# A change to a kernel

A Trainium2 kernel in Tile. Each change is traced through the code before it is run; then its result is given, and at the end why.

## The inputs

From the reference program:

~~~python
kernel_name = 'mk_gps_d1_gnn_r16_1fc262'
~~~

The reference program's inputs, by name, type and shape:

~~~text
x: float32 [3125, 256]
src: int32 [100000]
dst: int32 [100000]
L0_gnn_theta_w: float32 [256, 256]
L0_gnn_theta_b: float32 [256]
L0_gnn_phi_w: float32 [256, 256]
L0_gnn_phi_b: float32 [256]
L0_mix_w_qkv: float32 [1536, 256]
L0_mix_w_out: float32 [256, 512]
L0_mix_b_out: float32 [256]
L0_ffn_Wr: float32 [256, 8]
L0_ffn_br: float32 [8]
L0_ffn_ln_g: float32 [8, 256]
L0_ffn_ln_b: float32 [8, 256]
L0_ffn_W1: float32 [8, 256, 1024]
L0_ffn_b1: float32 [8, 1024]
L0_ffn_W2: float32 [8, 1024, 256]
L0_ffn_b2: float32 [8, 256]
~~~

## The kernel

This version passes the check below. Parts that the changes do not touch are left out, as marked.

~~~python
from contextlib import ExitStack
import concourse.bass as bass
import concourse.tile as tile
from concourse import mybir
from concourse._compat import with_exitstack
from concourse.masks import make_identity
F32 = mybir.dt.float32
BF16 = mybir.dt.bfloat16
I32 = mybir.dt.int32
I16 = mybir.dt.int16
U32 = mybir.dt.uint32
AF = mybir.ActivationFunctionType
OP = mybir.AluOpType
AX = mybir.AxisListType
PSUM = bass.MemoryType.PSUM
DRAM = bass.MemoryType.DRAM
P = 128
N = 3125
NT = 25
NP = NT * P
TAIL = N - (NT - 1) * P
D = 256
NE = 100000
T = 782
EP = P * T
HEADS, DH = 8, 64
INNER = HEADS * DH
E = 8
H = 1024
FC = H // P
SM = 4 + FC
EPS = 1e-5
NEG = -1.0e38
GROUPS = ((12, 25), (6, 12), (1, 6), (0, 1))
STEPS = (240, 161, 228, 153)
CAPS = (512, 256, 256)
G = len(GROUPS)
# ... lines 38 to 44 stand in the diff
@with_exitstack
def gps_layer(ctx: ExitStack, tc: tile.TileContext, x, src, dst, thetaT, phiT, gbias, wq, wkvT,
              woT, bout, wr, br, small, w1, w2, b2, out):
# ... lines 48 to 53 stand in the diff
    ahead = []
    def behind(now):
        for a in now:
            for b in ahead:
                tc.add_manual_dep(a.ins, b.ins.name, mybir.DependencyInfo(
                    mybir.DependencyClass.NoSync, mybir.DependencyReason.DATA), reason="issue order")
        ahead[:] = now
        issued.extend(now)
    def gather(to, table, index):
        got = nc.gpsimd.indirect_dma_start(out=to, out_offset=None, in_=table, in_offset=row_index(index))
        behind([got])
    def scatter(*rows):
        put = []
        for table, index, of in rows:
            put.append(nc.gpsimd.indirect_dma_start(out=table, out_offset=row_index(index), in_=of, in_offset=None))
            for b in put[:-1]:
                tc.declare_no_dep(put[-1].ins, b.ins, reason="distinct rows")
        behind(put)
    b_d = dram.tile([NP, D], F32, name="b_d")
    s_d = dram.tile([EP + 1, D], F32, name="s_d")
    c_d = dram.tile([NP + P, D], F32, name="c_d")
    xs_d = [dram.tile([E * cap + 2 * P * (GROUPS[g][1] - GROUPS[g][0]), D], F32, name=f"xs_d{g}")
            for g, cap in enumerate(CAPS)]
    ys_d = [dram.tile([E * cap + 1, D], F32, name=f"ys_d{g}") for g, cap in enumerate(CAPS)]
    ident = keep.tile([P, P], F32, name="ident")
    make_identity(nc, ident)
    win = ExitStack()
    wide = win.enter_context(tc.tile_pool(name="win", bufs=WN))
    mm = win.enter_context(tc.tile_pool(name="mm", bufs=2, space=PSUM))
    early = ExitStack()
    ea = early.enter_context(tc.tile_pool(name="early", bufs=1))
    apart = ea.tile([P, P], I32, name="apart")
    nc.gpsimd.iota(apart, pattern=[[1, P]], base=0, channel_multiplier=-1)
    before = keep.tile([P, P], F32, name="before")
    nc.vector.tensor_scalar(before, apart, 0.0, None, op0=OP.is_gt)
# ... lines 89 to 96 left out
    ones = keep.tile([P, P], F32, name="ones")
    nc.vector.memset(ones, 1.0)
# ... lines 99 to 112 left out
    x_sb = keep.tile([P, NT, D], F32, name="x_sb")
# ... lines 114 to 116 left out
    carry_i = keep.tile([P, G], I32, name="carry_i")
    through = keep.tile([P, G, P], F32, name="through")
    am_w = keep.tile([P, 2, 2 * D], F32, name="am_w")
    bias = keep.tile([1, 2 * D], F32, name="bias")
    wr_sb = keep.tile([P, 2, E], F32, name="wr_sb")
    br_sb = keep.tile([1, E], F32, name="br_sb")
    b2_sb = keep.tile([E, D], F32, name="b2_sb")
    sm = keep.tile([P, SM, E], F32, name="sm")
    bad = keep.tile([P, G], F32, name="bad")
# ... lines 126 to 128 left out
    full = keep.tile([P, E], F32, name="full")
# ... lines 130 to 133 left out
    def load_x():
        nc.vector.memset(x_sb[:, NT - 1, :], 0.0)
        for i0 in range(0, NT - 1, 6):
            nc.sync.dma_start(x_sb[:, i0:i0 + 6, :], x_rows[:, i0:i0 + 6, :])
        nc.sync.dma_start(x_sb[0:TAIL, NT - 1, :], x[(NT - 1) * P:N])
    def moments(pool, of, n):
        st = pool.tile([P, nc.vector.BN_STATS_DIM], F32, name=f"st{n}")
        nc.vector.bn_stats(st, of)
        mv = pool.tile([P, nc.vector.BN_AGGR_DIM], F32, name=f"mv{n}")
        nc.vector.bn_aggr(mv, st)
        return mv[:, 0:1], mv[:, 1:2]
    def normalize(to, of, mean, rs):
        nc.vector.tensor_scalar(to, of, mean, rs, op0=OP.subtract, op1=OP.mult)
    def norm_stages(work, ps, i, wb=None, b_rows=None, held=None):
        mean, var = moments(work, x_sb[:, i, :], 0)
        rs = work.tile([P, 1], F32, name="rs")
        nc.scalar.activation(rs, var, AF.Sqrt, bias=eps)
# ... lines 151 to 153 left out
        normalize(xn, x_sb[:, i, :], mean, rs)
        tr = ps.tile([P, 2, P], F32, name="tr")
        for c in range(2):
            nc.tensor.transpose(tr[:, c, :], xn[:, c * P:(c + 1) * P], ident)
        yield
        nc.scalar.copy(xnT[:, i], tr)
        yield
        if wb is not None:
            bp = ps.tile([P, D], F32, name="bp")
# ... lines 163 to 165 left out
            if i % 5 == 0:
                held["bt"] = work.tile([P, 5, D], F32, name="bt", bufs=2)
            nc.scalar.copy(held["bt"][:, i % 5, :], bp)
            if i % 5 == 4:
                nc.sync.dma_start(b_rows[:, i - 4:i + 1, :], held["bt"])
    def skewed(pieces, stages, also):
        pieces = list(pieces)
        for k in range(len(pieces) + max(ago for _, ago in stages)):
# ... lines 174 to 178 left out
    def search(pool, work, ps, flat):
        table = flat.rearrange("(r t) -> r t", t=KEYS)
        ends = work.tile([P, 2], I32, name="ends")
        with nc.allow_non_contiguous_dma(reason="one edge of each run"):
# ... lines 183 to 188 left out
        past_p = ps.tile([P, NT, 2], F32, name="past_p")
# ... lines 190 to 194 left out
        run = pool.tile([P, NT], F32, name="run")
        nc.vector.tensor_reduce(run, past_p, AX.X, OP.add)
        keys = {}
        def fetch():
            run_i = pool.tile([P, NT], I32, name="run_i")
            nc.vector.tensor_copy(run_i, run)
# ... lines 201 to 203 left out
        return run, keys, fetch
    def places(pool, ps, run, keys, bound):
        upto = pool.tile([P, NT + 1], F32, name="upto")
        nc.vector.memset(upto[:, NT:NT + 1], 0.0)
        for i in reversed(range(NT)):
            hit = pool.tile([P, KEYS], BF16, name="hit", bufs=2)
            nc.vector.tensor_scalar(hit, keys[i], node[:, i:i + 1], 0.0, op0=OP.is_ge, op1=OP.add,
                                    accum_out=upto[:, i:i + 1])
            yield 2
        nc.vector.scalar_tensor_tensor(upto[:, 0:NT], run, float(KEYS), upto[:, 0:NT], op0=OP.mult, op1=OP.add)
        next_p = ps.tile([P, NT], F32, name="mm")
# ... lines 215 to 219 left out
        nc.vector.tensor_tensor(has, has, upto[:, 0:NT], OP.mult)
        for (i0, i1), most in bound:
            nc.vector.tensor_scalar(end_i[:, i0:i1], has[:, i0:i1], float(most), None, op0=OP.min)
    def borders(pool, ps, firsts, lasts, ok):
# ... lines 224 to 230 left out
        next_p = ps.tile([P, n], F32, name="mm")
# ... lines 232 to 236 left out
        nc.vector.tensor_scalar(to, to, ok, None, op0=OP.mult)
        valid = pool.tile([P, n], F32, name="valid")
        nc.vector.tensor_scalar(valid, fl[:, 1, 0:n], 0.0, None, op0=OP.is_ge)
        nc.vector.tensor_tensor(to, to, valid, OP.mult)
        dump = pool.tile([P, 1], F32, name="dump")
        nc.vector.tensor_scalar(dump, lane, float(DUMP), None, op0=OP.add)
        nc.vector.tensor_scalar(valid, fl[:, 1, 0:n], dump, None, op0=OP.subtract)
        nc.vector.tensor_tensor(to, to, valid, OP.mult)
        nc.vector.tensor_scalar(carry_i[:, 0:n], to, dump, None, op0=OP.add)
        new = pool.tile([P, P], F32, name="new")
        rows = pool.tile([P, 2, P], F32, name="rows")
        for g in range(n):
            rows_p = ps.tile([P, 2, P], F32, name="mm")
            for k in range(2):
                nc.tensor.transpose(rows_p[:, k, :], fl[:, k, g:g + 1].to_broadcast([P, P]), ident)
            yield 2
            if g == 0:
                nc.vector.memset(new[:, 0:1], 1.0)
            else:
                nc.vector.tensor_tensor(new[:, 0:1], rows_p[:, 0, 0:1], rows[:, 1, P - 1:P], OP.not_equal)
            rows = pool.tile([P, 2, P], F32, name="rows")
            nc.vector.tensor_copy(rows, rows_p)
            nc.vector.tensor_tensor(new[:, 1:P], rows[:, 0, 1:P], rows[:, 1, 0:P - 1], OP.not_equal)
            nc.vector.tensor_tensor(through[:, g, :], rows[:, 0, :], rows[:, 1, :], OP.not_equal)
            nc.vector.tensor_tensor(through[:, g, :], through[:, g, :], new, OP.add)
            nc.vector.tensor_scalar(through[:, g, :], through[:, g, :], NEG, None, op0=OP.mult)
    def cuts(dstI, lo, hi):
        nc.vector.tensor_tensor(cut[:, lo + 1:hi], dstI[:, lo + 1:hi], dstI[:, lo:hi - 1], OP.not_equal)
        nc.vector.tensor_scalar(cut[:, lo + 1:hi], cut[:, lo + 1:hi], NEG, None, op0=OP.mult)
    def fold(g, j, t, last):
        if last is not None:
            nc.vector.scalar_tensor_tensor(g[:, j, :], last, cut[:, t:t + 1], g[:, j, :], op0=OP.add, op1=OP.max)
        return g[:, j, :]
    def carry(pool, ps, g, last, chain):
# ... lines 271 to 293 stand in the diff
        r1 = work.tile([P, D], F32, name="r1", bufs=4)
        gather(r1, table, end_i[:, i:i + 1])
        r2 = work.tile([P, D], F32, name="r2", bufs=4)
        nc.sync.dma_start(r2, c_d[i * P:(i + 1) * P, :])
        yield 2
        am = ps.tile([P, 2 * D], F32, name="am")
# ... lines 300 to 305 stand in the diff
        yield 5
        nc.vector.tensor_max(r1, r1, r2)
        nc.vector.tensor_add(r1, r1, give[:, 0:D])
        yield 1
        nc.vector.scalar_tensor_tensor(xi, r1, 0.0, xi, op0=OP.max, op1=OP.add)
        nc.vector.tensor_add(xi, xi, give[:, D:2 * D])
        yield 1
        mean, var = moments(work, xi, 1)
        rs = work.tile([P, 2], F32, name="rs1")
        nc.vector.tensor_scalar(rs[:, 0:1], var, EPS, None, op0=OP.add)
        nc.vector.reciprocal(rs[:, 1:2], rs[:, 0:1])
        nc.vector.tensor_scalar(rs[:, 1:2], rs[:, 1:2], var, EPS, op0=OP.mult, op1=OP.add)
        nc.scalar.activation(rs, rs, AF.Sqrt)
        yield 4
        nc.vector.reciprocal(rs, rs)
        xt = work.tile([P, D], F32, name="xt")
        normalize(xt, xi, mean, rs[:, 0:1])
        nc.scalar.activation(xn2[:, i, :], xt, AF.Copy, scale=rs[:, 1:2])
        yield 3
# ... lines 325 to 330 stand in the diff
        yield 2
        lg = ps.tile([P, E], F32, name="mm")
# ... lines 333 to 338 stand in the diff
        nc.vector.max(top, logit)
        nc.vector.max_index(top_i, top, logit)
    def shares(ro, i0, i1, top, top_i, made):
        nt = i1 - i0
        s0, s1 = share[:, 0, i0:i1], share[:, 1, i0:i1]
        nc.vector.tensor_sub(s1, top[:, :, 1], top[:, :, 0])
        nc.scalar.activation(s1, s1, AF.Exp)
        yield 4
        nc.vector.tensor_scalar(s0, s1, 1.0, None, op0=OP.add)
        nc.vector.reciprocal(s0, s0)
        nc.vector.tensor_mul(s1, s1, s0)
        which = ro.tile([P, nt, 2], F32, name="which")
        nc.vector.tensor_copy(which, top_i[:, :, 0:2])
        yield 1
        pick = ro.tile([P, 2, nt, E], F32, name="pick")
        for k in range(2):
            nc.vector.tensor_tensor(pick[:, k], which[:, :, k:k + 1].to_broadcast([P, nt, E]),
                                    count[:, None, :].to_broadcast([P, nt, E]), OP.is_equal)
        made.append(pick)
    def slots(ro, ps, g, pick):
        (i0, i1), cap = GROUPS[g], CAPS[g]
        nt = i1 - i0
        took = ro.tile([P, nt, E], F32, name="took")
        nc.vector.tensor_add(took, pick[:, 0], pick[:, 1])
        if i1 == NT:
            nc.vector.tensor_scalar(took[:, nt - 1, :], took[:, nt - 1, :], real, None, op0=OP.mult)
        cnt_p = ps.tile([P, 2, nt, E], F32, name="mm")
        nc.tensor.matmul(cnt_p[:, 0], before, took, start=True, stop=True)
        nc.tensor.matmul(cnt_p[:, 1], ones, took, start=True, stop=True)
# ... lines 368 to 371 left out
        for e in range(E):
            nc.vector.tensor_tensor_scan(upto[:, e, :], ones[:, 0:nt], tot[:, e, :], 0.0, op0=OP.mult, op1=OP.add)
            yield 0.25
        nc.vector.tensor_sub(upto, upto, tot)
        rank = ro.tile([P, nt, E], F32, name="rank")
        nc.vector.tensor_tensor(rank, cnt_p[:, 0], upto.rearrange("p e i -> p i e"), OP.add)
        over = ro.tile([P, nt, E], F32, name="over")
        nc.vector.tensor_scalar(over, rank, float(cap), None, op0=OP.is_ge)
        lost = ro.tile([P, nt, E], F32, name="lost")
        nc.vector.tensor_tensor(lost, over, took, OP.mult)
        nc.vector.tensor_reduce(bad[:, 1 + g:2 + g], lost.rearrange("p i e -> p (i e)"), AX.X, OP.add)
        yield 1
        base = ro.tile([P, E], F32, name="base")
        nc.vector.tensor_scalar(base, count, float(cap), None, op0=OP.mult)
        nc.vector.tensor_tensor(rank, rank, base[:, None, :].to_broadcast([P, nt, E]), OP.add)
        dump = ro.tile([P, nt], F32, name="dump2")
        nc.vector.tensor_scalar(dump, node[:, i0:i1], float(E * cap - i0 * P), None, op0=OP.add)
        away = ro.tile([P, nt, E], F32, name="away")
        nc.vector.tensor_tensor(away, dump[:, :, None].to_broadcast([P, nt, E]), rank, OP.subtract)
        nc.vector.tensor_tensor(away, away, over, OP.mult)
        nc.vector.tensor_tensor(rank, rank, away, OP.add)
        yield 1
        mine = ro.tile([P, 2, nt, E], F32, name="mine")
        nc.vector.tensor_tensor(mine, pick, rank[:, None, :, :].to_broadcast([P, 2, nt, E]), OP.mult)
        slot_f = ro.tile([P, 2, nt], F32, name="slot_f")
        nc.vector.tensor_reduce(slot_f, mine, AX.X, OP.add)
        nc.vector.tensor_scalar(from_i[:, :, i0:i1], slot_f, float(E * cap), None, op0=OP.min)
        out2 = ro.tile([P, nt], F32, name="out2")
        nc.vector.tensor_scalar(out2, slot_f[:, 1, :], float(E * cap), float(nt * P), op0=OP.is_ge, op1=OP.mult)
        nc.vector.tensor_tensor(slot_f[:, 1, :], slot_f[:, 1, :], out2, OP.add)
# ... lines 402 to 478 stand in the diff
        nc.vector.tensor_add(full, by[:, 0, :], by[:, 1, :])
        tr = mm.tile([P, 2, P], F32, name="mm")
# ... lines 481 to 515 stand in the diff
        for _ in steps:
            pass
    ET = mybir.EngineType
    by_hand = ExitStack()
    by_hand.enter_context(tc.manual_schedule(engines={ET.PE, ET.DVE, ET.Activation, ET.SP}))
    first = ExitStack()
    work = first.enter_context(tc.tile_pool(name="first", bufs=3))
    once = first.enter_context(tc.tile_pool(name="once", bufs=1))
    ps1 = first.enter_context(tc.tile_pool(name="first_p", bufs=2, space=PSUM))
    ps0 = first.enter_context(tc.tile_pool(name="past_p", bufs=1, space=PSUM))
    wb = once.tile([P, 2, D], F32, name="wb")
    nc.scalar.dma_start(am_w[:, :, 0:D], thetaT.rearrange("(c p) o -> p c o", p=P))
    nc.scalar.dma_start(wb, phiT.rearrange("(c p) o -> p c o", p=P))
    run, keys, run_keys = search(ea, once, ps0, dst)
    load_x()
    nc.vector.tensor_sub(wb, wb, am_w[:, :, 0:D])
    for g in range(G):
        nc.sync.dma_start(srcI[:, COL[g]:COL[g + 1]], rows_of(src, g))
        nc.sync.dma_start(dstI[:, COL[g]:COL[g + 1]], rows_of(dst, g))
    b_rows = b_d.rearrange("(i p) d -> p i d", p=P)
    b_held = {}
    skewed((norm_stages(work, ps1, i, wb, b_rows, b_held) for i in range(NT)), ((4, 5), (3, 4), (2, 3), (1, 2), (0, 0)), {8: run_keys})
    first.close()
    ea = early.enter_context(tc.tile_pool(name="early2", bufs=1))
    wkv = ea.tile([P, 2, 2 * INNER], F32, name="wkv")
    nc.scalar.dma_start(wkv, wkvT.rearrange("(c p) e -> p c e", p=P))
    mixp = early.enter_context(tc.tile_pool(name="mix", bufs=2))
    p1 = early.enter_context(tc.tile_pool(name="p1", bufs=1, space=PSUM))
    p2 = early.enter_context(tc.tile_pool(name="p2", bufs=2, space=PSUM))
# ... lines 545 to 549 left out
    def loads():
# ... lines 551 to 555 left out
        nc.scalar.dma_start(b2_sb, b2)
        nc.scalar.dma_start(sm, small)
# ... lines 558 to 562 left out
        nc.vector.tensor_add(bias[:, 0:D], am_b[:, D:2 * D], am_b[:, 2 * D:3 * D])
        nc.vector.tensor_copy(bias[:, D:2 * D], am_b[:, 0:D])
# ... lines 565 to 568 left out
        nc.scalar.dma_start(c_rows, low.to_broadcast([P, NT, D]))
        for g, cap in enumerate(CAPS):
            nc.scalar.dma_start(ys_d[g][E * cap:E * cap + 1, :], zero[0:1, 0, :])
            fill = xs_d[g][0:E * cap].rearrange("(e p t) d -> e p t d", p=P, e=E)
            for e in range(E):
                yield 6
                nc.scalar.dma_start(fill[e], zero.to_broadcast([P, cap // P, D]))
    def order():
        for g in range(1, G):
            cuts(dstI, COL[g], COL[g + 1])
            yield 1
        fl = ea.tile([P, 2, G + 1], F32, name="fl")
        for g in range(G):
# ... lines 582 to 585 left out
        prev_p = mm.tile([P, G], F32, name="mm")
        nc.tensor.matmul(prev_p, one_less, fl[:, 1, 1:G + 1], start=True, stop=False)
        nc.tensor.matmul(prev_p, wraps_b, fl[:, 1, 0:G], start=False, stop=True)
# ... lines 589 to 591 left out
        nc.vector.tensor_reduce(bad[:, 0:1], rises, AX.X, OP.add)
        yield 1
        flag = ea.tile([P, 2 * G], F32, name="flag")
        nc.vector.memset(flag[:, G:G + 1], 0.0)
        nc.vector.tensor_tensor(flag[:, 0:G], fl[:, 0, 0:G], prev_p, OP.is_gt)
        for g in range(1, G):
            nc.vector.tensor_scalar(flag[:, G + g:G + g + 1], fl[:, 0, g:g + 1], float(GROUPS[g - 1][0] * P), None,
                                    op0=OP.is_ge)
        rise = ea.tile([P, 1], F32, name="rise")
        nc.vector.tensor_reduce(rise, flag, AX.X, OP.add)
        nc.vector.tensor_add(bad[:, 0:1], bad[:, 0:1], rise)
        yield 1
        all_p = mm.tile([P, 1], F32, name="mm")
        nc.tensor.matmul(all_p, ones, bad[:, 0:1], start=True, stop=True)
# ... lines 606 to 608 left out
        firsts = [dstI[:, COL[g]:COL[g] + 1] for g in range(G)]
        lasts = [dstI[:, COL[g + 1] - 1:COL[g + 1]] for g in range(G)]
        yield from borders(ea, mm, firsts, lasts, ok)
        yield from places(ea, mm, run, keys, [(GROUPS[g], P * COL[g + 1]) for g in range(G)])
    dots_p = p1.tile([P, 4, P], F32, name="dots_p")
    def mixer_weights():
        wm = ea.tile([P, 2 * 2 * HEADS], F32, name="wm")
        wkv_h = wkv.rearrange("p c (h e) -> p (c h) e", e=DH)
        nc.vector.tensor_reduce(wm, wkv_h, AX.X, OP.add)
        nc.vector.tensor_scalar(wm, wm, 1.0 / DH, None, op0=OP.mult)
        nc.vector.tensor_tensor(wkv_h, wkv_h, wm[:, :, None].to_broadcast([P, 4 * HEADS, DH]), OP.subtract)
    def mixer(i):
# ... lines 621 to 629 left out
        nc.scalar.copy(vn, kv[:, 1, :])
        yield 3
        var = mixp.tile([P, 2 * HEADS], F32, name="var")
        nc.vector.tensor_reduce(var, sq, AX.X, OP.add)
        yield 2
        rs = mixp.tile([P, 2 * HEADS], F32, name="rsk")
        nc.scalar.activation(rs, var, AF.Sqrt, bias=eps, scale=1.0 / DH)
        yield 2
        nc.vector.reciprocal(rs, rs)
        both = mixp.tile([P, HEADS], F32, name="both")
        nc.vector.tensor_mul(both, rs[:, 0:HEADS], rs[:, HEADS:2 * HEADS])
        kn = mixp.tile([P, HEADS, DH], F32, name="kn")
        nc.vector.tensor_tensor(kn, kv[:, 0, :].rearrange("p (h e) -> p h e", e=DH),
                                both[:, :, None].to_broadcast([P, HEADS, DH]), OP.mult)
        yield 3
        knf = kn.rearrange("p h e -> p (h e)")
        for r in range(4):
            nc.tensor.matmul(dots_p[:, r, :], vn[:, r * P:(r + 1) * P], knf[:, r * P:(r + 1) * P],
                             start=(i == 0 and r == 0), stop=(i == NT - 1), skip_group_check=True)
    def mixer_product():
        yield 6
        dt = ea.tile([P, 4, P], F32, name="dt")
        nc.vector.memset(dt, 0.0)
        for s in range(2):
            half = slice(s * DH, (s + 1) * DH)
            nc.vector.tensor_scalar(dt[half, :, half], dots_p[half, :, half], 1.0 / N, None, op0=OP.mult)
        yield 1
        gs = ea.tile([P, 4, D], F32, name="gs")
        for r in range(4):
            gp = mm.tile([P, D], F32, name="mm")
            nc.tensor.matmul(gp, dt[:, r, :], wo_sb[:, r, :], start=True, stop=True)
            yield 2
            nc.scalar.copy(gs[:, r, :], gp)
        for c in range(2):
            mp = mm.tile([P, D], F32, name="mm")
            for r in range(4):
# ... lines 666 to 672 stand in the diff
        tasks.append([clock["now"] if at is None else at, clock["tasks"], task])
    def tick():
        while True:
            due = [t for t in tasks if t[0] <= clock["now"]]
            if not due:
                return
            one = min(due)
            before_it = len(issued)
            wait = next(one[2], None)
            if wait is None:
                tasks.remove(one)
            else:
                one[0] += wait
            clock["now"] += len(issued) - before_it
    late = ExitStack()
    at_hand = {}
    chain = []
    def open_late():
        early.close()
        for name, n in (("tok", 2), ("route", 1), ("wts", 2), ("act", 2), ("end", 4)):
# ... lines 693 to 700 stand in the diff
    both_ps = Both()
    def all_done(some):
        return not any(t[2] is one for t in tasks for one in some)
    def group(g):
        i0, i1 = GROUPS[g]
# ... lines 706 to 711 stand in the diff
        for i in range(i0, i1):
            one = token_tile(at_hand["tok"], both_ps, i, s_d[0:1 + P * COL[g + 1], :], top[:, i - i0, :],
                             top_i[:, i - i0, :])
            mine.append(one)
            start(one)
            yield PER_TILE
        while not all_done(mine):
            yield 1
        yield 1
        made = []
# ... lines 722 to 728 stand in the diff
        put = []
        for i in range(i0, i1):
            n = rows_in(i)
            for k in range(2):
                put.append((xs_d[g][:], slot_i[0:n, k, i:i + 1], xn2[0:n, i, :]))
        scatter(*put)
# ... lines 735 to 750 stand in the diff
        for k in range(2):
            gather(y[k][0:n], ys_d[g][:], from_i[0:n, k, i:i + 1])
        yield 6
        nc.vector.scalar_tensor_tensor(y[0][0:n], y[0][0:n], share[0:n, 0, i:i + 1], x_sb[0:n, i, :],
                                       op0=OP.mult, op1=OP.add)
        nc.vector.scalar_tensor_tensor(y[1][0:n], y[1][0:n], share[0:n, 1, i:i + 1], y[0][0:n],
                                       op0=OP.mult, op1=OP.add)
        nc.sync.dma_start(out[i * P:i * P + n, :], y[1][0:n])
    def starts(g):
        n = -(-STEPS[g] // W)
        at = [STEPS[g] * k // n for k in range(n + 1)]
        return [(a, b - a) for a, b in zip(at, at[1:])]
    def folding():
        for g in range(G):
            last = None
            rows = s_d[1 + P * COL[g]:1 + P * COL[g + 1], :].rearrange("(p t) d -> p t d", t=STEPS[g])
            for w, (t0, n) in enumerate(starts(g)):
                for j in range(n):
                    while clock["edges"] < COL[g] + t0 + j + LAG and clock["edges"] < T + LAG:
                        yield 1
                    last = fold(wins[g, w], j, COL[g] + t0 + j, last)
                nc.sync.dma_start(rows[:, t0:t0 + n, :], wins[g, w][:, 0:n, :])
            clock["last"] = last
            if g == 0:
                open_late()
            start(group(g))
    wins = {}
# ... lines 778 to 780 left out
    def mixers():
# ... lines 782 to 784 left out
        for i in range(NT):
            start(mixer(i))
            yield PER_MIX
        yield 12
        yield from mixer_product()
    start(mixers())
    for g in range(G):
        for w, (t0, n) in enumerate(starts(g)):
            wins[g, w] = wide.tile([P, W, D], F32, name="g")
            for j in range(n):
                t = COL[g] + t0 + j
                gather(wins[g, w][:, j, :], b_d[:], srcI[:, t:t + 1])
                clock["now"] += 1
                clock["edges"] += 1
                tick()
    while tasks:
        clock["now"] += 1
        clock["edges"] += 1
        tick()
    sum_p = mm.tile([1, G], F32, name="mm")
    nc.tensor.matmul(sum_p, ones[:, 0:1], bad, start=True, stop=True)
    odd_f = keep.tile([1, 1], F32, name="odd_f")
    nc.vector.tensor_reduce(odd_f, sum_p, AX.X, OP.add)
# ... lines 808 to 810 left out
    late.close()
# ... lines 812 to 814 left out
    with tc.If(wrong > 0), tc.tile_pool(name="general", bufs=1) as ge:
        flat_d = dram.tile([EP], I32, name="flat_d")
        dstI = ge.tile([P, T], I32, name="dstI")
        with tc.tile_pool(name="sort", bufs=1) as so, tc.tile_pool(name="sort_w", bufs=2) as sw, \
                tc.tile_pool(name="sort_p", bufs=1, space=PSUM) as ps:
# ... lines 820 to 823 left out
            nc.vector.tensor_scalar(rec[:, :, 0], raw, -1.0, float(N - 1), op0=OP.mult, op1=OP.add)
# ... lines 825 to 834 left out
            for step in range(2):
# ... lines 836 to 842 left out
                for v in range(kinds):
                    eq = sw.tile([P, T], F32, name="eq")
                    nc.vector.tensor_scalar(eq, key, float(v), None, op0=OP.is_equal)
                    nc.vector.tensor_reduce(num[:, v:v + 1], eq, AX.X, OP.add)
                pre_p = ps.tile([P, LOW], F32, name="pre_p")
                nc.tensor.matmul(pre_p[:, 0:kinds], before, num[:, 0:kinds], start=True, stop=True)
                tot_p = ps.tile([P, LOW], F32, name="tot_p")
                nc.tensor.matmul(tot_p[:, 0:kinds], ones, num[:, 0:kinds], start=True, stop=True)
# ... lines 851 to 853 left out
                nc.vector.tensor_tensor_scan(base[:, 0:kinds], ones[:, 0:kinds], tot[:, 0:kinds], 0.0,
                                             op0=OP.mult, op1=OP.add)
                nc.vector.tensor_sub(base[:, 0:kinds], base[:, 0:kinds], tot[:, 0:kinds])
                nc.vector.tensor_add(base[:, 0:kinds], base[:, 0:kinds], pre_p[:, 0:kinds])
                nc.vector.tensor_scalar(base[:, 0:kinds], base[:, 0:kinds], -1.0, None, op0=OP.add)
                nc.vector.memset(pos, 0.0)
                for v in range(kinds):
                    eq = sw.tile([P, T], F32, name="eq")
                    nc.vector.tensor_scalar(eq, key, float(v), None, op0=OP.is_equal)
                    run_ = sw.tile([P, T], F32, name="run")
                    nc.vector.tensor_tensor_scan(run_, all1, eq, base[:, v:v + 1], op0=OP.mult, op1=OP.add)
# ... lines 865 to 871 left out
            nc.vector.tensor_scalar(dstI, rec[:, :, 0], -1.0, float(N - 1), op0=OP.mult, op1=OP.add)
            nc.vector.tensor_copy(srcI, rec[:, :, 1])
            nc.sync.dma_start(flat_d.rearrange("(p t) -> p t", p=P), dstI)
        load_x()
        with tc.tile_pool(name="again", bufs=1) as ag, tc.tile_pool(name="again_w", bufs=2) as aw, \
                tc.tile_pool(name="again_mm", bufs=2, space=PSUM) as ps, \
                tc.tile_pool(name="again_p", bufs=1, space=PSUM) as ps1:
            run, keys, run_keys = search(ag, ag, ps1, flat_d)
            run_keys()
            all_of(places(ag, ps, run, keys, [((0, NT), EP)]))
            yes = ag.tile([P, 1], F32, name="yes")
            nc.vector.memset(yes, 1.0)
            all_of(borders(ag, ps, [dstI[:, 0:1]], [dstI[:, T - 1:T]], yes))
            cuts(dstI, 0, T)
            low = ag.tile([P, 1, D], F32, name="low")
            nc.vector.memset(low, NEG)
            nc.sync.dma_start(c_rows, low.to_broadcast([P, NT, D]))
            for i in range(NT):
                all_of(norm_stages(aw, ps1, i))
            rows = s_d[1:1 + EP, :].rearrange("(p t) d -> p t d", t=T)
            last = None
            for t0 in range(0, T, W):
                n = min(W, T - t0)
                g = aw.tile([P, W, D], F32, name="g")
                for j in range(n):
                    gather(g[:, j, :], b_d[:], srcI[:, t0 + j:t0 + j + 1])
                for j in range(n):
                    last = fold(g, j, t0 + j, last)
# ... lines 900 to 916 stand in the diff
    import numpy as np
    import concourse.bacc as bacc
    from concourse.bass_utils import run_bass_kernel_spmd
    a = np.asarray
    qkv = a(L0_mix_w_qkv)
    fill = np.zeros(EP - NE, np.int32)
    small = np.concatenate([a(L0_ffn_ln_g).reshape(E, 2, P), a(L0_ffn_ln_b).reshape(E, 2, P),
                            a(L0_ffn_b1).reshape(E, FC, P)], axis=1).transpose(2, 1, 0)
    arrays = {
        "x": a(x),
        "src": np.concatenate([a(src)[::-1], fill]),
        "dst": np.concatenate([a(dst)[::-1], np.full_like(fill, -1)]),
        "thetaT": a(L0_gnn_theta_w).T,
        "phiT": a(L0_gnn_phi_w).T,
        "gbias": np.concatenate([a(L0_gnn_theta_b), a(L0_gnn_phi_b)])[None],
        "wq": qkv[:INNER],
        "wkvT": qkv[INNER:].T,
        "woT": a(L0_mix_w_out).T,
        "bout": a(L0_mix_b_out)[None],
        "wr": a(L0_ffn_Wr),
        "br": a(L0_ffn_br)[None],
        "small": small,
        "w1": a(L0_ffn_W1).reshape(E, 2, P, FC, P).transpose(0, 2, 1, 3, 4),
        "w2": a(L0_ffn_W2).reshape(E, FC, P, D).transpose(0, 2, 1, 3),
        "b2": a(L0_ffn_b2),
    }
    arrays = {f"in_{k}": np.ascontiguousarray(v) for k, v in arrays.items()}
# ... lines 944 to 950 left out
~~~

## The check

Each version is built for the chip and then run in the instruction-level simulator with its race detector on. The run must end, and the outputs must be finite and agree with the reference within bounds. A version can fail by a data race, a semaphore race, a deadlock, NaN or inf, wrong values, a read of memory that it has not written, or a refusal by the build. The simulator fills memory that was never written with NaN and refuses most reads of bytes that still belong to an earlier tile. Tile gives a tile its slot at its first write; tiles of one tag take their slots in the order in which the code first writes them, while other ready work may be reordered; a deadlock over slots is found when the kernel is built.

## Change 1, to the kernel above

~~~diff
--- before.py
+++ after.py
@@ -38,7 +38,9 @@
 COL = [sum(STEPS[:g]) for g in range(G + 1)]
 W = 8
 WN = 4
-LAG, CARRIED, PER_TILE, PER_MIX, COST = 6, 4, 6, 8, 1.6
+LAG, CARRIED, PER_TILE, PER_MIX = 6, 4, 6, 8
+TICK = 1.25
+ROWS = 256
 KEYS = 391
 KR = EP // KEYS
 DUMP = NP
@@ -48,6 +50,9 @@
     nc = tc.nc
     keep = ctx.enter_context(tc.tile_pool(name="keep", bufs=1))
     dram = ctx.enter_context(tc.tile_pool(name="dram", bufs=1, space=DRAM))
+    clock = {"now": 0.0, "edges": 0, "tasks": 0, "pe": 0.0}
+    def on_pe(us):
+        clock["pe"] = max(clock["pe"], clock["now"]) + us / TICK
     def row_index(ap):
         return bass.IndirectOffsetOnAxis(ap=ap, axis=0)
     issued = []
@@ -271,23 +276,22 @@
         lt_p = ps.tile([P, 2, P], F32, name="mm")
         for c in range(2):
             nc.tensor.transpose(lt_p[:, c, :], last[:, c * P:(c + 1) * P], ident)
+        on_pe(0.7)
         yield 3
-        lt = pool.tile([P, 2, P], F32, name="lt", bufs=1)
-        nc.scalar.copy(lt, lt_p)
-        yield 2
         st = pool.tile([P, 2, P], F32, name="ct", bufs=2)
         for c in range(2):
-            nc.vector.tensor_tensor_scan(st[:, c, :], through[:, g, :], lt[:, c, :],
+            nc.vector.tensor_tensor_scan(st[:, c, :], through[:, g, :], lt_p[:, c, :],
                                          chain[0][:, c, P - 1:P] if chain else 0.0, op0=OP.add, op1=OP.max)
         chain[:] = [st]
         yield 2
         cr_p = ps.tile([P, D], F32, name="mm")
         for c in range(2):
             nc.tensor.transpose(cr_p[:, c * P:(c + 1) * P], st[:, c, :], ident)
+        on_pe(0.7)
         yield 3
         cr = pool.tile([P, D], F32, name="cr", bufs=1)
-        nc.scalar.copy(cr, cr_p)
-        yield 4
+        nc.vector.tensor_copy(cr, cr_p)
+        yield 3
         scatter((c_d[:], carry_i[:, g:g + 1], cr))
     def token_tile(work, ps, i, table, top, top_i):
         xi = x_sb[:, i, :]
@@ -300,6 +304,7 @@
         nc.tensor.matmul(am, ones[0:1, :], bias, start=True, stop=False)
         for c in range(2):
             nc.tensor.matmul(am, xnT[:, i, c, :], am_w[:, c, :], start=False, stop=(c == 1))
+        on_pe(2.6)
         yield 3
         give = work.tile([P, 2 * D], F32, name="give")
         nc.scalar.copy(give, am)
@@ -325,6 +330,7 @@
         tr = ps.tile([P, 2, P], F32, name="mm")
         for c in range(2):
             nc.tensor.transpose(tr[:, c, :], xt[:, c * P:(c + 1) * P], ident)
+        on_pe(0.6)
         yield 3
         xtT = work.tile([P, 2, P], F32, name="xtT")
         nc.scalar.copy(xtT, tr)
@@ -333,6 +339,7 @@
         nc.tensor.matmul(lg, ones[0:1, :], br_sb, start=True, stop=False)
         for c in range(2):
             nc.tensor.matmul(lg, xtT[:, c, :], wr_sb[:, c, :], start=False, stop=(c == 1))
+        on_pe(0.5)
         yield 6
         logit = work.tile([P, E], F32, name="logit")
         nc.vector.tensor_copy(logit, lg)
@@ -402,77 +409,122 @@
         nc.vector.tensor_copy(slot_i[:, :, i0:i1], slot_f)
     def rows_in(i):
         return P if i < NT - 1 else TAIL
-    def load_expert(wts, e):
-        w1t = wts.tile([P, 2, FC, P], F32, name="w1t")
-        nc.scalar.dma_start(w1t, w1[e])
-        w2t = wts.tile([P, FC, D], F32, name="w2t")
-        nc.scalar.dma_start(w2t, w2[e])
-        return w1t, w2t
-    def hidden(ps, hT, w1t, xe, e, n):
-        for f in range(FC):
-            hp = ps.tile([P, 512], F32, name="hp")
-            for c in range(2):
-                nc.tensor.matmul(hp[:, 0:n], w1t[:, c, f, :], xe[:, c, 0:n], start=(c == 0), stop=(c == 1))
-            nc.scalar.activation(hT[:, f, 0:n], hp[:, 0:n], AF.Gelu, bias=sm[:, 4 + f, e:e + 1])
-            yield f
-    def second(yp, hT, w2t, s, half, more=True):
-        for f in range(half * FC // 2, (half + 1) * FC // 2):
-            nc.tensor.matmul(yp, hT[:, f, s * P:(s + 1) * P], w2t[:, f, :], start=(f == 0),
-                             stop=(f == FC - 1 and not more))
-    def experts(wts, act, ps, hT, g):
+    def load_w1(pool, e, queue, name="w1t"):
+        w1t = pool.tile([P, 2, FC, P], F32, name=name)
+        queue.dma_start(w1t, w1[e])
+        return w1t
+    def load_w2(pool, e, queue, name="w2t"):
+        w2t = pool.tile([P, FC, D], F32, name=name)
+        queue.dma_start(w2t, w2[e])
+        return w2t
+    class Units:
+        def __init__(self, ps, act, n, whole=False):
+            self.ps, self.act, self.n, self.behind, self.whole = ps, act, n, None, whole
+        def run(self, e, w1t, xe, w2t, done, between):
+            n = self.n
+            hT = self.act.tile([P, FC, ROWS], F32, name="hT")
+            for f in range(FC):
+                hp = self.ps.tile([P, ROWS], F32, name="hp")
+                for c in range(2):
+                    nc.tensor.matmul(hp[:, 0:n], w1t[:, c, f, :], xe[:, c, 0:n], start=(c == 0), stop=(c == 1))
+                nc.scalar.activation(hT[:, f, 0:n], hp[:, 0:n], AF.Gelu, bias=sm[:, 4 + f, e:e + 1])
+                on_pe(n / P * 0.46)
+                self.second(f)
+                if f in between:
+                    between[f]()
+                yield
+            self.second(FC)
+            self.behind = [hT, w2t, done, {}]
+        def second(self, f):
+            if self.behind is None:
+                return
+            hT, w2t, done, yp = self.behind
+            ns = self.n // P
+            per = FC * ns // FC
+            if f and f * per % FC == 0:
+                done(f * per // FC - 1, yp[f * per // FC - 1])
+            if f == FC:
+                return
+            for k in range(f * per, (f + 1) * per):
+                r, q = k // FC, k % FC
+                if q == 0:
+                    yp[r] = self.ps.tile([P, D], F32, name="yp")
+                nc.tensor.matmul(yp[r], hT[:, q, r * P:(r + 1) * P], w2t[:, q, :], start=(q == 0),
+                                 stop=(q == FC - 1 and self.whole))
+            on_pe(per * 0.46)
+        def last(self):
+            for f in range(FC + 1):
+                self.second(f)
+                yield
+    def room(least=0.25):
+        return max(least, clock["pe"] - clock["now"])
+    def experts(wts, act, ps, g, after=None):
         cap = CAPS[g]
-        ns = cap // P
-        xs_rows = xs_d[g][0:E * cap].rearrange("(e p s) d -> e p s d", p=P, s=ns)
-        ys_rows = ys_d[g][0:E * cap].rearrange("(e p s) d -> e p s d", p=P, s=ns)
+        nh = cap // ROWS
+        ns = ROWS // P
+        xs_rows = xs_d[g][0:E * cap].rearrange("(e p h s) d -> e h p s d", p=P, h=nh, s=ns)
+        ys_rows = ys_d[g][0:E * cap].rearrange("(e p h s) d -> e h p s d", p=P, h=nh, s=ns)
         held = {}
-        def load(e):
-            held["w", e] = load_expert(wts, e)
-            held["b", e] = wts.tile([1, D], F32, name="b2r")
-            nc.scalar.dma_start(held["b", e], b2[e:e + 1, :])
-        def rows(e):
-            held["xs", e] = act.tile([P, 4, D], F32, name="xs")
-            nc.scalar.dma_start(held["xs", e][:, 0:ns, :], xs_rows[e])
-        def turn(e, c):
-            tr = ps.tile([P, 4, P], F32, name="trf", bufs=1)
-            for s in range(ns):
-                nc.tensor.transpose(tr[:, s, :], held["xs", e][:, s, c * P:(c + 1) * P], ident)
-            return tr
-        def scaled(e, c, tr):
-            if not c:
-                held["xe", e] = act.tile([P, 2, 512], F32, name="xe")
-            nc.scalar.activation(held["xe", e][:, c, 0:cap], tr[:, 0:ns, :].rearrange("p s k -> p (s k)"),
-                                 AF.Identity, bias=sm[:, 2 + c, e:e + 1], scale=sm[:, c, e:e + 1])
-        rows(0)
-        for e in range(2):
-            load(e)
-        yield 4
-        rows(1)
-        for c in range(2):
-            tr = turn(0, c)
-            yield COST
-            scaled(0, c, tr)
-        for e in range(E):
-            for f in hidden(ps, hT, held["w", e][0], held["xe", e], e, cap):
-                if f == 0 and 0 < e < E - 1:
-                    load(e + 1)
-                    rows(e + 1)
-                yield cap / 512 * COST
-            ys = act.tile([P, 4, D], F32, name="ys", bufs=1)
-            for s in range(ns):
-                yp = ps.tile([P, D], F32, name="yp")
-                second(yp, hT, held["w", e][1], s, 0)
-                yield COST
-                ahead_of = s < 2 and e + 1 < E
-                if ahead_of:
-                    tr = turn(e + 1, s)
-                second(yp, hT, held["w", e][1], s, 1)
-                nc.tensor.matmul(yp, ones[0:1, :], held["b", e], start=False, stop=True)
-                yield COST * (1.6 if ahead_of else 1.2)
-                if ahead_of:
-                    scaled(e + 1, s, tr)
-                nc.scalar.copy(ys[:, s, :], yp)
-            nc.scalar.dma_start(ys_rows[e], ys[:, 0:ns, :])
-    def dense_tile(wts, act, ps, mm, hT, i, pick):
+        lots = [(e, h) for e in range(E) for h in range(nh)]
+        def rows(u):
+            if u < len(lots):
+                held["xs", u] = act.tile([P, ns, D], F32, name="xs", bufs=4)
+                nc.scalar.dma_start(held["xs", u], xs_rows[lots[u]])
+        def turn(u):
+            if u < len(lots):
+                tr = ps.tile([P, 2, ROWS], F32, name="trf", bufs=1)
+                for c in range(2):
+                    for r in range(ns):
+                        nc.tensor.transpose(tr[:, c, r * P:(r + 1) * P], held["xs", u][:, r, c * P:(c + 1) * P], ident)
+                on_pe(ns * 0.6)
+                held["tr", u] = tr
+        def scaled(u):
+            if u < len(lots):
+                e = lots[u][0]
+                held["xe", u] = act.tile([P, 2, ROWS], F32, name="xe")
+                for c in range(2):
+                    nc.scalar.activation(held["xe", u][:, c, :], held["tr", u][:, c, :], AF.Identity,
+                                         bias=sm[:, 2 + c, e:e + 1], scale=sm[:, c, e:e + 1])
+        def next_w1(e):
+            if e < E:
+                held["w1", e] = load_w1(wts, e, nc.scalar)
+            elif after is not None:
+                after["w1", e - E] = load_w1(wts, e - E, nc.scalar)
+        def next_w2(e):
+            if e < E:
+                held["w2", e] = load_w2(wts, e, nc.scalar)
+            elif after is not None:
+                after["w2", e - E] = load_w2(wts, e - E, nc.scalar)
+        units = Units(ps, act, ROWS)
+        for u in range(3):
+            rows(u)
+            if u < 2:
+                next_w1(u)
+        next_w2(0)
+        yield 8
+        turn(0)
+        yield 2
+        scaled(0)
+        yield 2
+        for u, (e, h) in enumerate(lots):
+            ys = act.tile([P, ns, D], F32, name="ys")
+            def done(r, yp, e=e, h=h, ys=ys):
+                nc.tensor.matmul(yp, ident[0:E, e:e + 1].to_broadcast([E, P]), b2_sb, start=False, stop=True)
+                nc.scalar.copy(ys[:, r, :], yp)
+                if r == ns - 1:
+                    nc.scalar.dma_start(ys_rows[e, h], ys)
+            between = {1: lambda u=u: rows(u + 3), 4: lambda u=u: turn(u + 1), 6: lambda u=u: scaled(u + 1)}
+            if h == 0:
+                if e:
+                    between[0] = lambda e=e: next_w1(e + 1)
+                between[7] = lambda e=e: next_w2(e + 1)
+            for _ in units.run(e, held["w1", e], held["xe", u], held["w2", e], done, between):
+                yield room()
+        next_w1(E + 1)
+        for _ in units.last():
+            yield room()
+        next_w2(E + 1)
+    def dense_tile(act, ps, mm, i, pick, held, next_w1, next_w2, ahead_of):
         by = act.tile([P, 2, E], F32, name="by", bufs=1)
         for k in range(2):
             nc.vector.tensor_scalar(by[:, k, :], pick[:, k, 0, :], share[:, k, i:i + 1], None, op0=OP.mult)
@@ -481,35 +533,40 @@
         for c in range(2):
             nc.tensor.transpose(tr[:, c, :], xn2[:, i, c * P:(c + 1) * P], ident)
         xT = act.tile([P, 2, P], F32, name="xT", bufs=1)
-        nc.scalar.copy(xT, tr)
-        held = {}
+        nc.vector.tensor_copy(xT, tr)
+        yield 1
         def scaled(e):
-            held["xe", e] = act.tile([P, 2, 512], F32, name="xe")
-            for c in range(2):
-                nc.vector.tensor_scalar(held["xe", e][:, c, 0:P], xT[:, c, :], sm[:, c, e:e + 1],
-                                        sm[:, 2 + c, e:e + 1], op0=OP.mult, op1=OP.add)
-        for e in range(2):
-            held["w", e] = load_expert(wts, e)
+            if e < E:
+                held["xe", e] = act.tile([P, 2, ROWS], F32, name="xe")
+                for c in range(2):
+                    nc.vector.tensor_scalar(held["xe", e][:, c, 0:P], xT[:, c, :], sm[:, c, e:e + 1],
+                                            sm[:, 2 + c, e:e + 1], op0=OP.mult, op1=OP.add)
         scaled(0)
         o = act.tile([P, D], F32, name="o", bufs=1)
+        def second_bias():
+            bt_p = mm.tile([E, P], F32, name="mm")
+            nc.tensor.transpose(bt_p, full, ident)
+            bt = act.tile([E, P], F32, name="bt", bufs=1)
+            nc.vector.tensor_copy(bt, bt_p)
+            held["bt"] = bt
+        def add_bias():
+            bb = mm.tile([P, D], F32, name="mm")
+            nc.tensor.matmul(bb, held["bt"], b2_sb, start=True, stop=True)
+            nc.vector.tensor_add(o, x_sb[:, i, :], bb)
+        units = Units(ps, act, P, True)
         for e in range(E):
-            for f in hidden(ps, hT, held["w", e][0], held["xe", e], e, P):
-                if f == 0 and 0 < e < E - 1:
-                    held["w", e + 1] = load_expert(wts, e + 1)
-            if e + 1 < E:
-                scaled(e + 1)
+            def done(r, yp, e=e):
+                nc.vector.scalar_tensor_tensor(o, yp, full[:, e:e + 1], o, op0=OP.mult, op1=OP.add)
+            between = {1: lambda e=e: scaled(e + 1)}
             if e == 0:
-                bt_p = mm.tile([E, P], F32, name="mm")
-                nc.tensor.transpose(bt_p, full, ident)
-                bt = act.tile([E, P], F32, name="bt", bufs=1)
-                nc.scalar.copy(bt, bt_p)
-                bb = mm.tile([P, D], F32, name="mm")
-                nc.tensor.matmul(bb, bt, b2_sb, start=True, stop=True)
-                nc.vector.tensor_add(o, x_sb[:, i, :], bb)
-            yp = ps.tile([P, D], F32, name="yp")
-            second(yp, hT, held["w", e][1], 0, 0)
-            second(yp, hT, held["w", e][1], 0, 1, False)
-            nc.vector.scalar_tensor_tensor(o, yp, full[:, e:e + 1], o, op0=OP.mult, op1=OP.add)
+                between.update({2: second_bias, 4: add_bias})
+            if e:
+                between[0] = lambda e=e: next_w1(e - 1 + ahead_of)
+                between[7] = lambda e=e: next_w2(e - 1 + ahead_of)
+            for _ in units.run(e, held["w1", e], held["xe", e], held["w2", e], done, between):
+                yield 1
+        for _ in units.last():
+            yield 1
         n = rows_in(i)
         nc.sync.dma_start(out[i * P:i * P + n, :], o[0:n])
     def all_of(steps):
@@ -666,7 +723,6 @@
                 nc.tensor.matmul(mp, wq_sb[:, r, c * P:(c + 1) * P], gs[:, r, :], start=(r == 0), stop=(r == 3))
             yield 3
             nc.scalar.copy(am_w[:, c, D:2 * D], mp)
-    clock = {"now": 0.0, "edges": 0, "tasks": 0}
     tasks = []
     def start(task, at=None):
         clock["tasks"] += 1
@@ -693,8 +749,7 @@
             at_hand[name] = late.enter_context(tc.tile_pool(name=name, bufs=n))
         at_hand["ffp"] = late.enter_context(tc.tile_pool(name="ffp", bufs=2, space=PSUM))
         at_hand["amp"] = late.enter_context(tc.tile_pool(name="amp", bufs=1, space=PSUM))
-        hold = late.enter_context(tc.tile_pool(name="hold", bufs=1))
-        at_hand["hT"] = hold.tile([P, FC, 512], F32, name="hT")
+        at_hand["dense"] = {}
     class Both:
         def tile(self, shape, dt, name):
             return (at_hand["amp"] if name == "am" else mm).tile(shape, dt, name=name)
@@ -706,6 +761,10 @@
         ro = at_hand["route"]
         top = ro.tile([P, i1 - i0, E], F32, name="top")
         top_i = ro.tile([P, i1 - i0, E], U32, name="top_i")
+        if g == G - 1:
+            for e in (2, 3):
+                dense_w1(e)
+                dense_w2(e)
         yield from carry(at_hand["tok"], mm, g, clock["last"], chain)
         yield CARRIED
         mine = []
@@ -722,7 +781,7 @@
         yield from shares(ro, i0, i1, top, top_i, made)
         yield 1
         if g == G - 1:
-            dense_tile(at_hand["wts"], at_hand["act"], at_hand["ffp"], mm, at_hand["hT"], 0, made[0])
+            yield from dense_tile(at_hand["act"], at_hand["ffp"], mm, 0, made[0], at_hand["dense"], dense_w1, dense_w2, 4)
             return
         yield from slots(ro, mm, g, made[0])
         yield 6
@@ -735,16 +794,24 @@
         yield 1
         while clock.get("ffn") is not None and not all_done([clock["ffn"]]):
             yield 1
-        clock["ffn"] = experts(at_hand["wts"], at_hand["act"], at_hand["ffp"], at_hand["hT"], g)
+        clock["ffn"] = experts(at_hand["wts"], at_hand["act"], at_hand["ffp"], g, at_hand["dense"] if g == G - 2 else None)
         start(clock["ffn"])
         yield 1
         ffn = clock["ffn"]
         while not all_done([ffn]):
             yield 1
-        yield 16
+        yield 24
         for i in range(i0, i1):
             start(combine(g, i))
             yield 4
+    def dense_w1(e):
+        if e < E:
+            at_hand["dense"]["w1", e] = (load_w1(wide, e, nc.sync, "g") if e // 2 % 2 else
+                                         load_w1(at_hand["wts"], e, nc.sync))
+    def dense_w2(e):
+        if e < E:
+            at_hand["dense"]["w2", e] = (load_w2(wide, e, nc.sync, "g") if e // 2 % 2 else
+                                         load_w2(at_hand["wts"], e, nc.sync))
     def combine(g, i):
         n = rows_in(i)
         y = [at_hand["end"].tile([P, D], F32, name=f"y{k}") for k in range(2)]
@@ -900,17 +967,25 @@
                 nc.sync.dma_start(rows[:, t0:t0 + n, :], g[:, 0:n, :])
             all_of(carry(ag, ps, 0, last, []))
         with tc.tile_pool(name="all", bufs=2) as al, tc.tile_pool(name="all_w", bufs=2) as aw, \
-                tc.tile_pool(name="all_1", bufs=1) as a1, \
                 tc.tile_pool(name="all_p", bufs=2, space=PSUM) as ps, \
                 tc.tile_pool(name="all_mm", bufs=1, space=PSUM) as pm:
-            hT = a1.tile([P, FC, 512], F32, name="hT")
             for i in range(NT):
                 top = al.tile([P, 1, E], F32, name="top")
                 top_i = al.tile([P, 1, E], U32, name="top_i")
                 all_of(token_tile(al, pm, i, s_d[:], top[:, 0, :], top_i[:, 0, :]))
                 made = []
                 all_of(shares(al, i, i + 1, top, top_i, made))
-                dense_tile(aw, al, ps, pm, hT, i, made[0])
+                held = {}
+                def next_w1(e):
+                    if e < E:
+                        held["w1", e] = load_w1(aw, e, nc.sync)
+                def next_w2(e):
+                    if e < E:
+                        held["w2", e] = load_w2(aw, e, nc.sync)
+                for e in range(2):
+                    next_w1(e)
+                    next_w2(e)
+                all_of(dense_tile(al, ps, pm, i, made[0], held, next_w1, next_w2, 2))
 def kernel(x, src, dst, L0_gnn_theta_w, L0_gnn_theta_b, L0_gnn_phi_w, L0_gnn_phi_b, L0_mix_w_qkv,
            L0_mix_w_out, L0_mix_b_out, L0_ffn_Wr, L0_ffn_br, L0_ffn_ln_g, L0_ffn_ln_b, L0_ffn_W1,
            L0_ffn_b1, L0_ffn_W2, L0_ffn_b2):
~~~

### Trace

1. Hunks in order.
- Constants: `COST` goes, `TICK`/`ROWS` arrive. `clock` moves to the top with a `pe` entry and `on_pe`.
- `carry`: tile `lt` goes, the scans read `lt_p` (PSUM), and `cr` is copied by VectorE.
- `token_tile`: `on_pe` calls only.
- Experts: `load_w1`/`load_w2`, `Units` (tags hT, hp, yp), lots of 256 rows (xs bufs 4, xe, trf, ys), and a bias from `b2_sb` through `ident`.
- `dense_tile` becomes a generator whose weights arrive in `held`.
- `open_late` drops `hold` and adds `at_hand["dense"]`.
- `group`: the last group loads experts 2 and 3 into `wide`, tag "g". `experts(2)` gets `after`.
- General path: pool `a1` goes, with local `next_w1`/`next_w2`.

2. `carry`. `tensor_tensor_scan(st[:, c, :], through[:, g, :], lt_p[:, c, :], ...)` has one tensor input in PSUM and one in SBUF; the initial value is in SBUF. The Trainium skill's PSUM page allows VectorE one PSUM tensor input. `lt_p` is fully written by both transposes. The output is SBUF fp32. Legal, and `cr` is still written before the scatter.

3. PSUM banks. ffp, bufs 2: hp [128,256] fp32 pads to one bank ×2, yp ×2, trf [128,2,256] = 2048 bytes ×1. With amp 1 and mm 2 that is 8, as before. Each hp, yp and am accumulation has a bank of its own, so no second `start` clears an open group. In the general path hp 2 + yp 2 + mm 1 + am 1 = 6.

4. SBUF. Before: hT 16, xs 8, xe 8, ys 4 KiB, plus b2r. Now: hT 16, xs 4×2 = 8, xe 4, ys 4 KiB. It shrinks. In `wide`, w1t is 2·8·128·4 = 8 KiB and w2t 8·256·4 = 8 KiB, equal to the window's 8·256·4, so the slot size holds.

5. `Units` by hand, n = 256. ns = 2, per = 2. At f=0, k=0,1 are yp[0] q=0,1; at f=3, q=6,7; at f=4 `done(0, yp[0])` runs first, then yp[1] starts; at f=8 `done(1, yp[1])`, then return. For n = 128: per = 1, done only at f=8, with `whole` setting stop at q=7. In the expert case stop comes from the bias matmul in `done`. Its lhsT `ident[0:E, e:e+1].to_broadcast([E, P])` is 1 only in row e, so the product is b2[e] in every row; K = 8 on both sides. `b2_sb` is loaded in `loads`.

6. Row mapping. `"(e p h s) d -> e h p s d"` is used for both xs and ys. xs[:, r, :] is transposed into columns r·128.., hT keeps them, yp[r] returns to ys[:, r, :]. For cap 512, h runs over 0,1; for 256 only 0. The mapping is identical in and out.

7. Slots in `experts`. hT(u+1) is taken when hT(u-1) is finished: its last matmul was `second(7)` in unit u. xe(u+1) at f=6 takes that of u-1. rows(u+3) at f=1 takes the xs slot of u-1, whose transposes are done. trf for u+1 comes after `scaled(u)`. w1(e+1) at (e,0), f=0 takes w1(e-1)'s slot, last read in the previous unit. w2(e+1) at f=7 comes after `second(7)`, the last read of w2(e-1). Each ACT-queue wait points at PE work emitted earlier, so no cycle forms.

8. Handing over: `after["w1",0]` at e=7, f=0; `["w2",0]` at e=7, f=7; `["w1",1]` after the runs, `["w2",1]` after `last`. Each again takes a finished slot. The dense tile then takes 4,5 from `wts` and 6,7 from "g": `e // 2 % 2` is 1 for 2,3,6,7. w1 4 at e=1, f=0 replaces w1 0; w2 4 at e=1, f=7 replaces w2 0 after its q=7 matmul; 6 replaces 2 in the same way at e=3.

9. Do the "g" loads for 2 and 3 block? They are emitted before `carry`, while `clock["last"]` is a slice of the final window. The four tiles need the last four window slots, so w2 3 waits on the transposes of `last`, emitted after it. Those transposes run on PE and need `last` from DVE plus an mm slot; neither depends on a later SP instruction. SP waits, PE goes on, the slot is released. The final windows' stores precede these loads on SP. No cycle.

10. Does `dense_tile` find `held["w1",0]` and `held["w2",0]`? The last group has no wait on `clock["ffn"]`, so the emission clock decides. Let group 2 start at S and a token tile take T. `experts(2)` starts near S + 15 (carry) + 24 (five tiles) + T + about 30 for shares, slots and the ten scatters, so S+69+T, provided experts(1) is over. w2 0 appears after about 12 + 6 + 56·1.47 + 7 + 4 ≈ 111 ticks, so S+180+T. Group 3 starts 152 edges later plus about 28 ticks of scatters and gathers, and reaches `dense_tile` near S+180+25+T. That leaves about 25 ticks, though partly left-out yields make it an estimate. `["w2",1]` comes about 7 ticks after `["w2",0]`, and the dense tile needs it 8 ticks into its run.

11. Is experts(1) over by then? Experts(0) starts near 406 and ends near 646; experts(1) then ends near 785; group 2 wants its turn near 825. No delay results. With this order the dense tile's hT and yp do not compete with live expert units.

12. Dense tile values. `o` is first written in `add_bias` at e=0, f=4; the first `done` is emitted at e=1's f loop end (f=8). `bt` is written at f=2 and read at f=4. `scaled(e+1)` at f=1 precedes unit e+1. `full` is written before the transpose. hp's `n` columns are fully written before Gelu reads them.

13. General path. w1/w2 0,1 are loaded first, then `e-1+2` gives 2 at e=1 up to 7 at e=6; index 8 is skipped. With one mm slot, tr, bt_p and bb are each read before the next is needed. `made` and `held` are fresh per tile.

14. Weighing: no operand, slot, order or value fault was found. The riskiest accesses are the weights in `at_hand["dense"]`, closed by `after["w2", e - E] = load_w2(...)` falling some ticks before the dense tile, and the "g" tiles waiting on `last`, closed by the PE transposes being independent of SP. The residual risk is the emission timing. The forecast is a pass.

Verdict before the run: it passes the check (chance of passing: 80 in 100).

### Result

The version passed the check.

## Why change 1 passed

A near version deadlocked:

~~~text
DeadlockException: Deadlock detected!
Tile w2t_4194 (needed by I-4195, InstDMACopy from kernel.py::418) is waiting for a slot of tag 'w2t' (without tag= or offset=, a tile's tag is its name) of pool 'wts' (bufs=2); all of that tag's slots are held by w2t_3878, w2t_3963.
Tile hp_4251 (needed by I-4252, InstMatmult from kernel.py::429) is waiting for a slot of tag 'hp' (without tag= or offset=, a tile's tag is its name) of pool 'ffp' (bufs=2); all of that tag's slots are held by hp_4207, hp_4222.
[cut]
~~~

From that version to this one:

~~~diff
--- before.py
+++ after.py
@@ -518,5 +518,5 @@
                 if e:
                     between[0] = lambda e=e: next_w1(e + 1)
-                between[2] = lambda e=e: next_w2(e + 1)
+                between[7] = lambda e=e: next_w2(e + 1)
             for _ in units.run(e, held["w1", e], held["xe", u], held["w2", e], done, between):
                 yield room()
~~~

The tightest place is the ACT queue in `experts`, which carries both the weight loads and the Gelus. Unit (e, 0) still runs the second product of the unit before it: `self.second(f)` reads the older `w2t` up to f=7. `wts` has two `w2t` slots, so `next_w2(e + 1)` needs the slot of expert e-1. The printed `between[7]` runs after `second(7)`, that expert's last read, so for its slot the load waits only on PE work already issued.

The near version called it at `between[2]`. The ACT queue then stopped at that load with Gelus 3 onward behind it. PE could fill two `hp` tiles, likely f=3 and f=4, and then needed a third before it reached the remaining `second` calls. The message shows both ends: `w2t_4194` waits with both slots held, and `hp_4251` waits with both slots held by `hp_4207` and `hp_4222`. The f numbers are likely, as the message does not print them.

The deciding rule comes from the code and the message: with ACT and PE in written order under `manual_schedule`, a load must not wait on PE work that needs a later ACT instruction. The build found the cycle, so that version never reached a chip.

The trace in hindsight. Step 7 decided it: "w2(e+1) at f=7 comes after `second(7)`, the last read of w2(e-1)", exactly the line the near version lacks. Step 7 is too broad in "Each ACT-queue wait points at PE work emitted earlier": the copies into `ys` wait for the store of `ys` two units back, a DMA. Step 10 says the dense tile needs `["w2",1]` "8 ticks into its run"; its `yield 1` and eight unit yields make nine. Its "152 edges later" is one short: by the wait in `folding`, group 2 starts at edge 628 + 6 = 634 and group 3 at 781 + 6 = 787, which is 153. Steps 10 and 11 are estimates over left-out yields; the pass settles that the dense weights exist in time, not the margin of 25. Step 14 ranks that handover above the w2 load. The pass also settles step 9's doubt over the "g" tiles.

To carry over. When a weight load shares an in-order queue with the activations that drain PSUM, check that the last read of the slot it takes is issued before it, counting any product deferred into the next unit.
